# A change to a kernel

A Trainium2 kernel in raw Bass. Each change is traced through the code before it is run; then its result is given, and at the end why.

## The inputs

From the reference program:

~~~python
kernel_name = 'mk_prb_d2_jaxref_r8_1b3f9f'
~~~

The reference program's inputs, by name, type and shape:

~~~text
L0_attn_seq: float32 [4, 256, 256]
L0_attn_w_norm: float32 [256]
L0_attn_w_qkv: float32 [256, 6144]
L0_attn_w_out: float32 [2048, 256]
L0_attn_pm: float32 [2, 32, 16, 64]
L0_ffn_weight: float32 [256, 256]
L0_ffn_bias: float32 [256]
L0_ffn_ln_gamma: float32 [256]
L0_ffn_ln_beta: float32 [256]
L1_attn_w_qkv: float32 [2560, 256]
L1_attn_w_o: float32 [256, 2048]
L1_ffn_w_fc: float32 [1024, 256]
L1_ffn_w_proj: float32 [256, 1024]
~~~

## The kernel

This version passes the check below. Parts that the changes do not touch are left out, as marked.

~~~python
from contextlib import ExitStack
import numpy as np
import concourse.bass as bass
from concourse import mybir
F32 = mybir.dt.float32
F32R = mybir.dt.float32r
BF16 = mybir.dt.bfloat16
ALU = mybir.AluOpType
ACT = mybir.ActivationFunctionType
AX = mybir.AxisListType
P = 128
B, SEQ, DIM = 4, 256, 256
KC = DIM // P
H, DH = 32, 64
HKV = 4
HG = H // HKV
HC = H * DH // P
QKV1 = (H + 2 * HKV) * DH
FF = 4 * DIM
THETA = 10000.0
EPS_LN, EPS_BIT = 1e-5, 1e-6
EPS_RMS = float(np.finfo(np.float32).eps)
MAGIC = 1.5 * 2.0 ** 23
MASKED = -1e30
WQ0_PIECES = 4
RING = 6
ITS = B * HKV
UNITS = 6
N_UNITS = ITS * UNITS
C_ID, C_MASK, C_EVEN, C_ONE, C_QC = (P * i for i in range(5))
C_QS, C_KC, C_KS, C_ALL = (C_QC + SEQ * i for i in range(1, 5))
def constants():
# ... lines 33 to 39 left out
    ang = np.arange(SEQ, dtype=np.float32)[None] * np.tile(inv, P // inv.size)[:, None]
# ... lines 41 to 47 left out
ORDER = ([("wq0T", j) for j in range(HC // 2)] + [("yT0", b) for b in range(B)]
# ... lines 49 to 51 left out
RING_QKV = 3
assert len(ORDER) % RING == 0
UNIT = {key: n for n, key in enumerate(ORDER)}
RELEASES = {"yT0": "act", "ffn0T": "act", "wq0T": "act", "score0": "dve", "qkvT": "dve", "probT0": "act",
            "out0": "dve", "fcT": "act", "yT1": "dve"}
HI = {u: sum(w in ("qkvT", "yT1") for w, _ in ORDER[:n + 1]) for u, n in UNIT.items()}
def released(engine, n):
    return sum(RELEASES[what] == engine for what, _ in ORDER[:n + 1])
def build(nc, seq, w_qkv0, w_out0, pm, w_ffn0, bias0, w_qkv1, w_o1, w_fc, w_proj, vec, const, out):
    with ExitStack() as ctx:
        def sb(name, shape, dt=F32):
            return ctx.enter_context(nc.sbuf_tensor(name, shape, dt))
        def sem(name):
            return ctx.enter_context(nc.semaphore(name))
        bank = [ctx.enter_context(nc.psum_tensor(f"bank{i}", [P, 512], F32)) for i in range(8)]
# ... lines 67 to 89 left out
        def at(name, offset, shape, dt=F32):
            ends[0] = max(ends[0], offset + 4 * int(np.prod(shape[1:])))
            return nc.alloc_sbuf_tensor_at(name, shape, dt, offset=base + offset)
        K = 1024
        y0 = at("y0", 0, [P, B, 2, DIM])
        qkvT = [at(f"qkvT_{w}", 20 * K * i, [P, KC, QKV1], F32R) for i, w in enumerate(("hi", "lo"))]
        xT = [at(f"xT_{w}", 40 * K + 8 * K * i, [P, KC, B * SEQ], F32R) for i, w in enumerate(("hi", "lo"))]
        fcT = at("fcT", 56 * K, [P, KC, FF], F32R)
        projT = at("projT", 64 * K, [P, FF // P, DIM], F32R)
        woT = [at(f"woT_{w}", 72 * K + 16 * K * i, [P, HC, DIM], F32R) for i, w in enumerate(("hi", "lo"))]
        blk_v = at("blk_v", 72 * K, [P, HC * 68])
        small = at("small", 77 * K, [P, 4, 2 * H * B])
        probT0 = at("probT0", 81 * K, [2 * H + 1, B * P])
        xrT = at("xrT", 83 * K, [P, KC, B * P])
        wout0 = at("wout0", 88 * K, [P, HC, DIM])
        wq0 = at("wq0", 104 * K, [P, KC, H * DH])
        y1 = at("y1", 104 * K, [P, B, 2, DIM])
        ffn_h = [at(f"ffn_h{t}", k * K, [P, FF]) for t, k in enumerate((104, 112, 108, 116, 128, 132, 112, 116))]
        oT = [[at(f"oT{i}_{w}", k * K + 4 * K * j, [P, 4, SEQ], F32R) for j, w in enumerate(("hi", "lo"))]
              for i, k in enumerate((112, 64))]
        nat_qkv = at("nat_qkv", 120 * K, [P, QKV1 // P, DIM])
        qT = [at(f"qT{i}", 120 * K + 8 * K * i, [P, HG, SEQ], F32R) for i in range(2)]
        raw = at("raw", 136 * K, [P, 2, 512])
        hT = [[at(f"hT{i}_{w}", 140 * K + 8 * K * i + 4 * K * j, [P, FF // P, P], F32R) for j, w in enumerate(("hi", "lo"))]
              for i in range(2)]
        prob = [at(f"prob{i}", 140 * K + 2 * K * i, [P, 512]) for i in range(3)]
        probT = [at(f"probT_{w}", k * K, [P, 4, 512], F32R) for w, k in (("hi", 104), ("lo", 146))]
        yT_full = at("yT_full", 156 * K, [P, B, 512])
        split = [at(f"split_{w}", 156 * K + 4 * K * i, [P, 2, 2, SEQ], F32R) for i, w in enumerate(("hi", "lo"))]
        nat_proj = at("nat_proj", 164 * K, [P, 2, FF])
        rope_a = at("rope_a", 164 * K, [P, 2, 512])
        rope_b = at("rope_b", 168 * K, [P, 2, 512])
        nat_fc = at("nat_fc", 180 * K, [P, FF // P, DIM])
        nat_o = at("nat_o", 172 * K, [P, 2, H * DH])
        kT = [at(f"kT{i}", k * K, [P, HKV, 2, SEQ], F32R) for i, k in enumerate((172, 56))]
        turned = at("turned", 180 * K, [P, 2, 512])
        v = [at(f"v{i}", 188 * K + 4 * DH * 33 * i, [P, 33 * DH], F32R) for i in range(2)]
        nat_ffn0 = at("nat_ffn0", 172 * K, [P, 2, DIM])
        ffn0T = at("ffn0T", 174 * K, [P, KC, DIM], F32R)
        pmn = at("pmn", 176 * K, [H, 2, 2, 2, DH])
        wq0T = at("wq0T", 140 * K, [P, 4, 512])
        m0 = at("m0", 148 * K, [2 * H + 1, DIM])
# ... lines 132 to 140 left out
        full_done, x_hi = sem("full_done"), sem("x_hi")
        hi_done = sem("hi_done")
        root_in, root_out = sem("root_in"), sem("root_out")
        const_done = sem("const_done")
        y0_done, y1_done = sem("y0_done"), sem("y1_done")
        sum_in, sum_out = sem("sum_in"), sem("sum_out")
        tern0, tern_fc, tern_proj = sem("tern0"), sem("tern_fc"), sem("tern_proj")
        lo0_done, y1_last = sem("lo0_done"), sem("y1_last")
        proj_full, proj_copied = sem("proj_full"), sem("proj_copied")
        zeroed, pm_full, blk_done = sem("zeroed"), sem("pm_full"), sem("blk_done")
        gT_done, g_T = sem("gT_done"), sem("g_T")
        g_mm, g_done, m_full, m_done = sem("g_mm"), sem("g_done"), sem("m_full"), sem("m_done")
        e_in, e_out, prob0 = sem("e_in"), sem("e_out"), sem("prob0")
        f_fac, f_fc, f_gelu, f_norm, f_y, f_T, f_hi, f_lo, f_out, f_add = (
            sem("f_" + n) for n in ("fac", "fc", "gelu", "norm", "y", "T", "hi", "lo", "out", "add"))
        sh_full, sh_hi, sh_done = sem("sh_full"), sem("sh_hi"), sem("sh_done")
        full = {6: sem("full6"), 7: sem("full7")}
        out_full, out_added = sem("out_full"), sem("out_added")
        v_zero = sem("v_zero")
        raw_done, rope_done, split_done = sem("raw_done"), sem("rope_done"), sem("split_done")
        turn_landed = [sem(f"turn_landed{i}") for i in range(2)]
        placed = [sem(f"placed{i}") for i in range(2)]
        s_full, s_max, s_exp, t_full, t_hi, t_lo, pv_done = (sem(n) for n in
                                                             ("s_full", "s_max", "s_exp", "t_full", "t_hi", "t_lo", "pv_done"))
        v_hi, v_done, rs_done, s_norm, o_hi, o_done = sem("v_hi"), sem("v_done"), sem("rs_done"), sem("s_norm"), sem("o_hi"), sem("o_done")
        stored = sem("stored")
        block = ctx.enter_context(nc.Block())
        BANK_O, BANK_OUT = 4, 5
        def of_batch(it):
            return it // HKV, it % HKV
        def fills_at(it, u):
            b, g = of_batch(it)
            if u == 5 and it + 2 < ITS:
                return [("q", it + 2, 0)]
            if u == 0 and it + 1 < ITS:
                return [("q", it + 1, 1)]
            if u == 4 and g == 1 and b + 1 < B:
                return [("k", b + 1)]
            if u == 4 and g == 2 and b + 1 < B:
                return [("v", b + 1)]
            return []
        PREPARE_STEPS = {5: [("k", 0)], 6: [("q", 0, 0)], 8: [("v", 0)], 9: [("q", 0, 1)], 11: [("q", 1, 0)]}
        FILL = ([f for step in sorted(PREPARE_STEPS) for f in PREPARE_STEPS[step]]
                + [f for it in range(ITS) for u in range(UNITS) for f in fills_at(it, u)])
        PLACE = {f: (6 + n % 2, n // 2) for n, f in enumerate(FILL)}
        BLOCKS = [f for f in FILL if f[0] != "v"]
        BLOCK = {f: n for n, f in enumerate(BLOCKS)}
        def moves(n):
            return 8 if BLOCKS[n][0] == "k" else 4
        def has_landed(engine, n):
            engine.wait_ge(placed[n % 2], 16 * sum(moves(m) for m in range(n % 2, n + 1, 2)))
        def rotated(n):
            return 2 * n + 1
        def filled_by(engine, f):
            b, n = PLACE[f]
            engine.wait_ge(full[b], n + 1)
            return bank[b]
        def emptied(engine, f):
            if f[0] == "v":
                engine.wait_ge(v_done, f[1] + 1)
            else:
                engine.wait_ge(raw_done, BLOCK[f] + 1)
        def unit_heads(u):
            c, h = ((1, 0), (1, 2), (0, 0), (0, 4), (1, 4), (1, 6))[u]
            return c, 2 if c else 4, h, P * (1 + c)
        def unit_columns(u):
            c, heads, h, _ = unit_heads(u)
            return slice(8 * c + h, 8 * c + h + heads)
        GROUPS = ((0, 1), (2,), (3,), (4, 5))
        GROUP_OF = {u: i for i, us in enumerate(GROUPS) for u in us}
        GROUP_AT = {4: (0, 0), 5: (0, 1), 0: (-1, 2), 2: (-1, 3)}
        def group_at(n):
            it, u = n // UNITS, n % UNITS
            if u not in GROUP_AT:
                return None
            back, i = GROUP_AT[u]
            return (it + back, i) if 0 <= it + back < ITS else None
        def group_place(it, i):
            c, j = unit_heads(GROUPS[i][0])[0], 2 * (i // 2)
            return [w[:, j:j + 2, P * c:P * c + P] for w in oT[it % 2]]
        def group_bank():
            return bank[BANK_O][:, 0:2 * P].rearrange("p (j q) -> p j q", q=P)
        def v_blocks(par):
            return v[par][:, 0:32 * DH].rearrange("p (g c w z d) -> p g c w z d", g=HKV, c=2, w=2, z=2)
        TILES = 8
        ALONE = 5
        STEPS = TILES + 4
        SHADE = [("qkvT", j) for j in range(RING_QKV, QKV1 // 256)] + [("woT", j) for j in range(HC // 2)]
        SHADE_EARLY = {2: (4,), 3: (7,), 4: (10,), 5: (13, 14)}
        SHADE_LATE = {0: (0, 1), 1: (2, 3), 2: (5, 6), 3: (8, 9), 4: (11, 12)}
        def hidden_bank(t, half):
            return bank[2 if half and t >= ALONE else 4]
        def shade_places(n):
            what, j = SHADE[n]
            src = bank[6 + n % 2][:, :].rearrange("p (k n) -> p k n", k=2)
            if what == "qkvT":
                return [w[:, :, 256 * j:256 * j + 256] for w in qkvT], src
            return [w[:, 2 * j:2 * j + 2, :] for w in woT], src
        def norm1(engine, b):
            for t in (2 * b, 2 * b + 1):
                ins = engine.tensor_scalar(y1[:, b, t % 2, :], x[:, b, t % 2, :], mv[:, t, 0:1], tok[:, 0, t:t + 1],
                                           ALU.subtract, ALU.mult)
            return ins
        @block.sync
        def _(sp):
            sp.dma_start(cst[:, 0:C_QC], const[:, 0:C_QC]).then_inc(ld["cst"], 16)
            for w in range(2):
                for d in range(2):
                    sp.dma_start(pmn[:, w, :, d, :], pm[w, :, 0:2, :]).then_inc(ld["pm"], 16)
            wq0_cols = w_qkv0.rearrange("(c p) n -> p c n", p=P)
            piece = H * DH // WQ0_PIECES
            for i in range(WQ0_PIECES):
                sp.dma_start(wq0[:, :, piece * i:piece * i + piece],
# ... lines 254 to 265 left out
            def turn_halves(n):
                sp.wait_ge(raw_done, n + 1)
                if n >= 2:
                    sp.wait_ge(rope_done, rotated(n - 2))
                d = DH // 2
                for at_row in range(0, P, DH):
                    lower, upper = slice(at_row, at_row + d), slice(at_row + d, at_row + DH)
                    sp.dma_start(turned[lower, n % 2, :], raw[upper, n % 2, :]).then_inc(turn_landed[n % 2], 16)
                    sp.dma_start(turned[upper, n % 2, :], raw[lower, n % 2, :]).then_inc(turn_landed[n % 2], 16)
            def place_heads(n):
                what, *which = BLOCKS[n]
                sp.wait_ge(split_done, n + 1)
                if what == "q":
                    it, half = which
                    if it >= 2:
                        sp.wait_ge(s_full, (it - 2) * UNITS + 3 * half + 3)
                else:
                    b = which[0]
                    if b >= 2:
                        sp.wait_ge(s_full, (b - 1) * HKV * UNITS)
                for w in range(2):
                    for s in range(2):
                        src = split[s][DH * w:DH * w + DH, n % 2, :, :].bitcast(F32)
                        if what == "q":
                            sp.dma_start(qT[it % 2][DH * s:DH * s + DH, 4 * half + w:4 * half + 4:2, :].bitcast(F32), src).then_inc(placed[n % 2], 16)
                        else:
                            for z in range(2):
                                sp.dma_start(kT[b % 2][DH * z:DH * z + DH, w:HKV:2, s, :].bitcast(F32), src).then_inc(placed[n % 2], 16)
            turn_halves(0)
            for n in range(len(BLOCKS)):
                if n + 1 < len(BLOCKS):
                    turn_halves(n + 1)
                place_heads(n)
# ... lines 299 to 306 left out
        def _(act):
            act.dma_start(vecs[:, :, :], vec).then_inc(ld["vec"], 16)
            act.dma_start(m0[2 * H:2 * H + 1, :], bias0.rearrange("(a n) -> a n", a=1)).then_inc(ld["bias"], 16)
            def unit(what, j=0):
                n = UNIT[(what, j)]
                act.wait_ge(filled, n + 1)
                return bank[n % RING]
            act.wait_ge(zeroed, 3)
            act.wait_ge(pm_full, 1)
            ps = bank[6][:, 0:4 * H].rearrange("p (w j c s) -> p w s c j", w=2, j=2, s=2)
            for w, blk in enumerate((blk_k, blk_v)):
                own = blk[:, :].rearrange("p (c n) -> p c n", n=68)
                for s in range(2):
                    rows = slice(DH * s, DH * s + DH)
                    ins = nc.scalar.activation(own[rows, :, 2 * s:2 * s + 2], ps[rows, w, s, :, :], ACT.Copy)
            ins.then_inc(blk_done, 1)
            for j in range(HC // 2):
                ps = unit("wq0T", j)
                if j >= 4:
                    act.wait_ge(g_mm, j - 3)
                nc.scalar.activation(wq0T[:, j % 4, :], ps[:, :], ACT.Copy).then_inc(rel["act"], 1)
            act.wait_ge(ld["vec"], 16)
            for b in range(B):
# ... lines 330 to 342 left out
            def fc_T(j):
                ps = unit("fcT", j)
                nc.scalar.activation(fcT[:, :, 256 * j:256 * j + 256], ps[:, :].rearrange("p (k n) -> p k n", k=KC),
                                     ACT.Identity, bias=neg_magic[:, 0:1]).then_inc(rel["act"], 1)
# ... lines 347 to 350 left out
            def qkv_hi(j):
                ps = unit("qkvT", j)
                nc.scalar.activation(qkvT[0][:, :, 256 * j:256 * j + 256], ps[:, :].rearrange("p (k n) -> p k n", k=KC),
                                     ACT.Copy).then_inc(hi_done, 1)
            def y1_hi(b):
                ps = unit("yT1", b)[:, :].rearrange("p (k e t) -> p k t e", k=KC, e=2)
                for k in range(KC):
                    ins = nc.scalar.activation(xT[0][:, k, SEQ * b:SEQ * b + SEQ].rearrange("p (t e) -> p t e", e=2),
                                               ps[:, k, :, :], ACT.Copy)
                ins.then_inc(hi_done, 1)
            for what, j in ORDER[UNIT[("fcT", 2)]:UNIT[("yT1", 2)]]:
                if what == "fcT":
                    fc_T(j)
                elif what == "probT0":
                    ps = unit("probT0")
                    nc.scalar.activation(probT0[0:2 * H, :], ps[0:2 * H, :], ACT.Copy).then_inc(rel["act"], 1)
                elif what == "qkvT":
                    qkv_hi(j)
                elif what == "yT1":
                    y1_hi(j)
            def copies(fills):
                for f in fills:
                    if f[0] == "v":
                        continue
                    n = BLOCK[f]
                    ps = filled_by(act, f)
                    if n >= 2:
                        act.wait_ge(rope_done, rotated(n - 2))
                    nc.scalar.activation(raw[:, n % 2, :], ps[:, :], ACT.Copy).then_inc(raw_done, 1)
            def gelu(t):
                act.wait_ge(f_fc, t + 1)
                for half in range(2):
                    ins = nc.scalar.activation(ffn_h[t][:, 512 * half:512 * half + 512],
                                               bank[2 * (t % 2) + half][:, :], ACT.Gelu, scale=ffac[:, t, 0:1])
                ins.then_inc(f_gelu, 1)
            def hidden_hi(t, half):
                if 0 <= t < TILES:
                    act.wait_ge(f_T, 2 * t + half + 1)
                    nc.scalar.activation(hT[t % 2][0][:, 4 * half:4 * half + 4, :],
                                         hidden_bank(t, half)[:, :].rearrange("p (k n) -> p k n", k=4),
                                         ACT.Copy).then_inc(f_hi, 1)
            def hidden_y(t):
                act.wait_ge(f_norm, t + 1)
                nc.scalar.activation(ffn_h[t][:, :], ffn_h[t][:, :], ACT.Identity, bias=ffac[:, t, 4:5],
                                     scale=ffac[:, t, 3:4]).then_inc(f_y, 1)
            def proj_hi(j):
                act.wait_ge(proj_full, j + 1)
                nc.scalar.activation(projT[:, 2 * j:2 * j + 2, :], bank[4 + j % 2][:, :].rearrange("p (k n) -> p k n", k=2),
                                     ACT.Identity, bias=neg_magic[:, 0:1]).then_inc(proj_copied, 1)
            def shade_hi(units):
                for n in units:
                    act.wait_ge(sh_full, n + 1)
                    (hi, _), src = shade_places(n)
                    nc.scalar.activation(hi, src, ACT.Copy).then_inc(sh_hi, 1)
            nc.scalar.activation(table_use[:, 0:1], neg_magic[:, :], ACT.Gelu)
            act.wait_ge(f_fac, 1)
            for step in range(STEPS):
                hidden_hi(step - 3, 0)
                if 0 <= step - 2 < TILES:
                    hidden_y(step - 2)
                copies(PREPARE_STEPS.get(step - 1, ()))
                shade_hi(SHADE_EARLY.get(step, ()))
                if step == 2:
# ... lines 414 to 417 left out
                    gelu(step)
                if step == 1:
                    y1_hi(2)
                    y1_hi(3)
                if step == 2:
                    proj_hi(2)
                    proj_hi(3)
                shade_hi(SHADE_LATE.get(step, ()))
            def probs(n):
                it, u = n // UNITS, n % UNITS
                if n >= 3:
                    act.wait_ge(t_full, n - 2)
                act.wait_ge(s_max, n + 1)
                _, heads, _, wide = unit_heads(u)
                first = unit_columns(u).start
                for j in range(heads):
                    ins = nc.scalar.activation(prob[n % 3][:, wide * j:wide * j + wide], bank[n % 2][:, wide * j:wide * j + wide],
                                               ACT.Exp, bias=neg_max[it % 2][:, first + j:first + j + 1],
                                               accum_out=sums[it % 2][:, first + j:first + j + 1])
                ins.then_inc(s_exp, 1)
            def probs_T(n):
                act.wait_ge(t_full, n + 1)
                if n >= 4:
                    act.wait_ge(pv_done, (n - 4) // UNITS * 4 + GROUP_OF[(n - 4) % UNITS] + 1)
                nc.scalar.activation(probT[0][:, n % 4, :], bank[2 + n % 2][:, :], ACT.Copy).then_inc(t_hi, 1)
            def heads_hi(it, i):
                act.wait_ge(pv_done, it * 4 + i + 1)
                nc.scalar.activation(group_place(it, i)[0], group_bank(), ACT.Copy).then_inc(o_hi, 1)
            copies(PREPARE_STEPS.get(STEPS - 1, ()))
            nc.scalar.activation(table_use[:, 1:2], neg_magic[:, :], ACT.Exp)
            for n in range(N_UNITS + 3):
                if 2 <= n < N_UNITS + 2:
                    probs_T(n - 2)
                if n < N_UNITS:
                    probs(n)
                if group_at(n):
                    heads_hi(*group_at(n))
                if n < N_UNITS:
                    copies(fills_at(n // UNITS, n % UNITS))
        @block.gpsimd
        def _(pool):
            pool.memset(blk_k[:, :], 0.0).then_inc(zeroed, 1)
            pool.memset(blk_v[:, :], 0.0).then_inc(zeroed, 1)
            pool.wait_ge(zeroed, 2)
            pool.memset(probT0[2 * H:2 * H + 1, :], 1.0).then_inc(zeroed, 1)
            pool.wait_ge(zeroed, 3)
            for par in range(2):
                pool.memset(v[par][:, :].bitcast(F32), 0.0).then_inc(v_zero, 1)
            pool.wait_ge(zeroed, 3)
            pool.memset(neg_half[:, :, :], -0.5).then_inc(zeroed, 1)
            pool.wait_ge(zeroed, 4)
            def root(a, n):
                pool.wait_ge(root_in, n)
                pool.tensor_tensor(a, a, neg_half[:, 0:a.shape[1], 0:a.shape[2]], ALU.pow).then_inc(root_out, 1)
            def own(ins, n):
                ins.then_inc(rope_done, 1)
                pool.wait_ge(rope_done, n)
# ... lines 475 to 481 left out
            def own_done(ins):
                made[0] += 1
                own(ins, made[0])
            def rope_products(n):
                at = C_KC if BLOCKS[n][0] == "k" else C_QC
                cos, sin = (cst[:, a:a + SEQ].rearrange("p (j t) -> p j t", j=1).to_broadcast([P, 2, SEQ]) for a in (at, at + SEQ))
                whole, half, a, z = (t[:, n % 2, :].rearrange("p (j t) -> p j t", j=2) for t in (raw, turned, rope_a, rope_b))
                pool.wait_ge(raw_done, n + 1)
                pool.tensor_tensor(a, whole, cos, ALU.mult)
                pool.wait_ge(turn_landed[n % 2], 64 * (n // 2 + 1))
                own_done(pool.tensor_tensor(z, half, sin, ALU.mult))
            def rope_sums(n):
                if n >= 2:
                    has_landed(pool, n - 2)
                a, z = (t[:, n % 2, :].rearrange("p (j t) -> p j t", j=2) for t in (rope_a, rope_b))
                hi, lo = (t[:, n % 2, :, :] for t in split)
                pool.tensor_tensor(hi, a, z, ALU.add)
                own_done(pool.tensor_tensor(a, a, z, ALU.add))
                pool.tensor_tensor(lo, a, hi.bitcast(F32), ALU.subtract).then_inc(split_done, 1)
            def tile_root(t):
                root(ffac[:, t:t + 1, 1:2], t + B + 3)
# ... lines 503 to 508 left out
            tile_root(TILES - 1)
            for n in range(1, len(BLOCKS)):
                rope_products(n)
                rope_sums(n)
        @block.vector
        def _(dve):
            count = [0]
            def link(ins):
                count[0] += 1
                ins.then_inc(s_dve, 1)
                dve.wait_ge(s_dve, count[0])
            def ask(dst, src, eps):
                dve.tensor_scalar(dst, src, eps, None, ALU.add).then_inc(root_in, 1)
            def unit(what, j=0):
                n = UNIT[(what, j)]
                dve.wait_ge(filled, n + 1)
                return bank[n % RING]
            def layer_stats(tiles):
                for t in tiles:
                    ins = dve.bn_stats(stats[:, t, :], x[:, t // 2, t % 2, :])
                link(ins)
                for t in tiles:
                    ins = dve.bn_aggr(mv[:, t, :], stats[:, t, :])
                link(ins)
# ... lines 533 to 549 left out
            dve.tensor_tensor(f1, ms, c, ALU.mult).then_inc(root_in, 1)
            for n, (name, w) in enumerate((("ffn0", nat_ffn0), ("fc", nat_fc))):
                dve.wait_ge(ld[name], 16)
                ins = dve.tensor_reduce(wsum[:, n:n + 1], w[:, :, :], AX.XY, ALU.add, apply_absolute_value=True)
# ... lines 554 to 560 left out
            def ternary(w, inverse):
                link(dve.tensor_scalar(w, w, inverse, 1.0, ALU.mult, ALU.min))
                return dve.tensor_scalar(w, w, -1.0, MAGIC, ALU.max, ALU.add)
# ... lines 564 to 573 left out
            def split_yT(b):
                dve.wait_ge(full_done, b + 1)
                at = slice(SEQ * b, SEQ * b + SEQ)
                whole = yT_full[:, b, :].rearrange("p (k t) -> p k t", k=KC)
                dve.tensor_copy(xT[0][:, :, at], whole).then_inc(x_hi, 1)
                dve.wait_ge(x_hi, b + 1)
                dve.tensor_tensor(xT[1][:, :, at], whole, xT[0][:, :, at].bitcast(F32), ALU.subtract).then_inc(lo0_done, 1)
            split_yT(0)
            split_yT(1)
# ... lines 583 to 612 left out
            def qkv_lo(j):
                ps = unit("qkvT", j)
                at = slice(256 * j, 256 * j + 256)
                dve.wait_ge(hi_done, HI[("qkvT", j)])
                dve.tensor_tensor(qkvT[1][:, :, at], ps[:, :].rearrange("p (k n) -> p k n", k=KC),
                                  qkvT[0][:, :, at].bitcast(F32), ALU.subtract).then_inc(rel["dve"], 1)
            def y1_lo(b):
                ps = unit("yT1", b)[:, :].rearrange("p (k e t) -> p k t e", k=KC, e=2)
                dve.wait_ge(hi_done, HI[("yT1", b)])
                for k in range(KC):
                    at = slice(SEQ * b, SEQ * b + SEQ)
                    ins = dve.tensor_tensor(xT[1][:, k, at].rearrange("p (t e) -> p t e", e=2), ps[:, k, :, :],
                                            xT[0][:, k, at].bitcast(F32).rearrange("p (t e) -> p t e", e=2), ALU.subtract)
                ins.then_inc(rel["dve"], 1)
            for j in range(2):
                qkv_lo(j)
            for what, b in ORDER[UNIT[("out0", 0)]:UNIT[("yT1", 2)]]:
                if what == "qkvT":
                    qkv_lo(b)
                elif what == "yT1":
                    y1_lo(b)
                else:
                    ps = unit("out0", b)
                    dve.tensor_tensor(x[:, b, :, :], x[:, b, :, :], ps[:, :].rearrange("p (e n) -> p e n", e=2),
# ... lines 637 to 652 left out
            def hidden_stats(t):
                dve.wait_ge(f_gelu, t + 1)
                dve.bn_stats(fstat[:, t, 0:6], ffn_h[t][:, 0:512])
                link(dve.bn_stats(fstat[:, t, 6:12], ffn_h[t][:, 512:1024]))
                link(dve.bn_aggr(fmv[:, t, :], fstat[:, t, :]))
                fm, fv = fmv[:, t, 0:1], fmv[:, t, 1:2]
                ask(ffac[:, t, 1:2], fv, EPS_BIT)
                link(dve.reciprocal(ffac[:, t, 2:3], fv))
                link(dve.tensor_tensor(ffac[:, t, 2:3], ffac[:, t, 2:3], fv, ALU.mult))
            def hidden_factors(t):
                dve.wait_ge(root_out, t + B + 3)
                link(dve.tensor_scalar(ffac[:, t, 3:4], ffac[:, t, 1:2], ffac[:, t, 2:3], wscale[:, 2:3], ALU.mult, ALU.mult))
                dve.tensor_scalar(ffac[:, t, 4:5], ffac[:, t, 3:4], fmv[:, t, 0:1], -1.0, ALU.mult, ALU.mult).then_inc(f_norm, 1)
            def hidden_lo(t, half):
                dve.wait_ge(f_hi, 2 * t + half + 1)
                dve.tensor_tensor(hT[t % 2][1][:, 4 * half:4 * half + 4, :], hidden_bank(t, half)[:, :].rearrange("p (k n) -> p k n", k=4),
                                  hT[t % 2][0][:, 4 * half:4 * half + 4, :].bitcast(F32), ALU.subtract).then_inc(f_lo, 1)
            def ffn_add(t):
                dve.wait_ge(f_out, t + 1)
                dve.tensor_tensor(x[:, t // 2, t % 2, :], x[:, t // 2, t % 2, :], bank[5][:, 0:DIM],
                                  ALU.add).then_inc(f_add, 1)
            def values(b):
                if b == 0:
                    dve.wait_ge(v_zero, 2)
                val = filled_by(dve, ("v", b))[:, :].rearrange("p (c g d) -> p c g d", c=2, g=HKV)
                hi, lo = (v_blocks(b % 2)[:, :, :, w, 1, :].rearrange("p g c d -> p c g d") for w in range(2))
                dve.tensor_copy(hi, val).then_inc(v_hi, 1)
                dve.wait_ge(v_hi, b + 1)
                dve.tensor_tensor(lo, val, hi.bitcast(F32), ALU.subtract).then_inc(v_done, 1)
            def new_values(fills):
                for what, *which in fills:
                    if what == "v":
                        values(*which)
            def shade_lo(units):
                for n in units:
                    dve.wait_ge(sh_hi, n + 1)
                    (hi, lo), src = shade_places(n)
                    dve.tensor_tensor(lo, src, hi.bitcast(F32), ALU.subtract).then_inc(sh_done, 1)
            for step in range(STEPS):
                t = step - 3
# ... lines 693 to 701 left out
                shade_lo(SHADE_EARLY.get(step, ()))
                new_values(PREPARE_STEPS.get(step - 1, ()))
                if 0 <= t < TILES:
                    hidden_lo(t, 1)
                if 1 <= step <= TILES:
                    hidden_factors(step - 1)
                if t >= 1:
                    ffn_add(t - 1)
                shade_lo(SHADE_LATE.get(step, ()))
            def maxima(n):
                dve.wait_ge(s_full, n + 1)
                _, heads, _, _ = unit_heads(n % UNITS)
                dve.tensor_reduce(neg_max[n // UNITS % 2][:, unit_columns(n % UNITS)],
                                  bank[n % 2][:, :].rearrange("p (h k) -> p h k", h=heads),
                                  AX.X, ALU.max, negate=True).then_inc(s_max, 1)
            def normalise(n):
                dve.wait_ge(s_exp, n + 1)
                _, heads, _, wide = unit_heads(n % UNITS)
                own = unit_columns(n % UNITS)
                par = n // UNITS % 2
                dve.reciprocal(rsum[par][:, own], sums[par][:, own]).then_inc(rs_done, 1)
                dve.wait_ge(rs_done, n + 1)
                share = rsum[par][:, own].rearrange("p (h k) -> p h k", k=1).to_broadcast([P, heads, wide])
                a = prob[n % 3][:, :].rearrange("p (h k) -> p h k", h=heads)
                dve.tensor_tensor(a, a, share, ALU.mult).then_inc(s_norm, 1)
            def probs_lo(n):
                dve.wait_ge(t_hi, n + 1)
                hi, lo = (w[:, n % 4, :] for w in probT)
                dve.tensor_tensor(lo, bank[2 + n % 2][:, :], hi.bitcast(F32), ALU.subtract).then_inc(t_lo, 1)
            def heads_lo(it, i):
                dve.wait_ge(o_hi, it * 4 + i + 1)
                hi, lo = group_place(it, i)
                dve.tensor_tensor(lo, group_bank(), hi.bitcast(F32), ALU.subtract).then_inc(o_done, 1)
            def add_out(b):
                dve.wait_ge(out_full, b + 1)
                dst = x[:, b, :, :]
                dve.tensor_tensor(dst, dst, bank[BANK_OUT][:, :].rearrange("p (e n) -> p e n", e=2), ALU.add).then_inc(out_added, 1)
            for n in range(N_UNITS + 3):
                if n < N_UNITS:
                    maxima(n)
                if 1 <= n < N_UNITS + 1:
                    normalise(n - 1)
                if 2 <= n < N_UNITS + 2:
                    probs_lo(n - 2)
                if group_at(n):
                    heads_lo(*group_at(n))
                if n < N_UNITS:
                    new_values(fills_at(n // UNITS, n % UNITS))
                if n % (HKV * UNITS) == UNITS - 1 and n >= HKV * UNITS:
                    add_out(n // (HKV * UNITS) - 1)
            add_out(B - 1)
        @block.tensor
        def _(pe):
            def ring(what, j=0):
                n = UNIT[(what, j)]
                if n >= RING:
                    engine = RELEASES[ORDER[n - RING][0]]
                    pe.wait_ge(rel[engine], released(engine, n - RING))
                return bank[n % RING]
            def transposes(ps, blocks):
                for j, a in enumerate(blocks):
                    ins = pe.transpose(ps[:, P * j:P * j + P], a, ident)
                return ins
# ... lines 765 to 772 left out
            def g_products(j):
                pe.wait_ge(rel["act"], released("act", UNIT[("wq0T", j)]))
                for c in (2 * j, 2 * j + 1):
                    ins = pe.matmul(bank[6][0:2 * H, 0:DIM], blk_k[:, 64 * c:64 * c + 64], wq0T[:, j % 4, DIM * (c % 2):DIM * (c % 2) + DIM],
                                    start=c == 0, stop=c == HC - 1)
                ins.then_inc(g_mm, 1)
# ... lines 779 to 814 left out
            def qkv_T(j):
                ps = ring("qkvT", j)
                transposes(ps, [nat_qkv[:, c, P * k:P * k + P] for k in range(KC) for c in (2 * j, 2 * j + 1)]).then_inc(filled, 1)
# ... lines 818 to 833 left out
            def out_0(b):
# ... lines 835 to 838 left out
                for e in range(2):
                    o = ps[:, DIM * e:DIM * e + DIM]
                    p = probT0[:, P * b:P * b + P] if e else cst[0:2 * H + 1, C_EVEN:C_EVEN + P]
                    pe.matmul(o, p, m0[:, :], start=True, stop=False)
                    for k in range(KC):
# ... lines 844 to 848 left out
            def y1_T(b):
                ps = ring("yT1", b)
                if b < B - 1:
                    pe.wait_ge(y1_done, b + 1)
                else:
                    pe.wait_ge(y1_last, 1)
                transposes(ps, [y1[:, b, e, P * k:P * k + P] for k in range(KC) for e in range(2)]).then_inc(filled, 1)
            for what, j in ORDER[UNIT[("out0", 0)]:UNIT[("yT1", 2)]]:
                if what == "out0":
                    out_0(j)
                elif what == "qkvT":
                    qkv_T(j)
                else:
                    y1_T(j)
            def fc(t):
                if t >= 2:
                    pe.wait_ge(f_gelu, t - 1)
                col = SEQ * (t // 2) + t % 2
                for half in range(2):
                    n = 0
                    for k in range(KC):
                        for s in range(2):
                            ins = pe.matmul(bank[2 * (t % 2) + half][:, :], xT[s][:, k, col:col + 2 * P - 1:2],
                                            fcT[:, k, 512 * half:512 * half + 512], start=n == 0, stop=n == 3)
                            n += 1
                ins.then_inc(f_fc, 1)
            def hidden_T(t, half):
                pe.wait_ge(f_y, t + 1)
                if t == ALONE and half == 1:
                    pe.wait_ge(f_gelu, TILES)
                elif t > ALONE:
                    pe.wait_ge(f_lo, 2 * t + half - 1)
                elif t or half:
                    pe.wait_ge(f_lo, 2 * t + half)
                transposes(hidden_bank(t, half), [ffn_h[t][:, P * k:P * k + P] for k in range(4 * half, 4 * half + 4)]).then_inc(f_T, 1)
            def proj(t):
                pe.wait_ge(f_lo, 2 * t + 2)
                if t >= 1:
                    pe.wait_ge(f_add, t)
                n = 0
                for k in range(FF // P):
                    for s in range(2):
                        ins = pe.matmul(bank[5][:, 0:DIM], hT[t % 2][s][:, k, :], projT[:, k, :],
                                        start=n == 0, stop=n == 2 * FF // P - 1)
                        n += 1
                ins.then_inc(f_out, 1)
            def shade_T(n):
                if n >= 2:
                    pe.wait_ge(sh_done, n - 1)
                what, j = SHADE[n]
                if what == "qkvT":
                    blocks = [nat_qkv[:, c, P * k:P * k + P] for k in range(KC) for c in (2 * j, 2 * j + 1)]
                else:
                    pe.wait_ge(ld["o"], 16)
                    blocks = [nat_o[:, k, P * c:P * c + P] for c in (2 * j, 2 * j + 1) for k in range(2)]
                transposes(bank[6 + n % 2], blocks).then_inc(sh_full, 1)
            W = [(0, 0), (1, 0), (0, 1)]
            def next_place(f):
                at = FILL.index(f)
                if at >= 2:
                    emptied(pe, FILL[at - 2])
                return PLACE[f][0]
            def project_heads(f, b, cols):
                place = next_place(f)
                for j in range(2):
                    i = 0
                    for s, w in W:
                        for k in range(KC):
                            at = cols + P * j
                            ins = pe.matmul(bank[place][:, SEQ * j:SEQ * j + SEQ], qkvT[w][:, k, at:at + P],
                                            xT[s][:, k, SEQ * b:SEQ * b + SEQ], start=i == 0, stop=i == 5)
                            i += 1
                ins.then_inc(full[place], 1)
            def project_values(f, b):
                place = next_place(f)
                cols = (H + HKV) * DH
                for c in range(2):
                    i = 0
                    for s, w in W:
                        for k in range(KC):
                            at = SEQ * b + P * c
                            ins = pe.matmul(bank[place][:, 256 * c:256 * c + 256], xT[s][:, k, at:at + P],
                                            qkvT[w][:, k, cols:cols + HKV * DH], start=i == 0, stop=i == 5)
                            i += 1
                ins.then_inc(full[place], 1)
            def fill(fills):
                for f in fills:
                    if f[0] == "q":
                        b, g = of_batch(f[1])
                        project_heads(f, b, HG * DH * g + 4 * DH * f[2])
                    elif f[0] == "k":
                        project_heads(f, f[1], H * DH)
                    else:
                        project_values(f, f[1])
            pe.wait_ge(rel["act"], released("act", len(ORDER) - 1))
            pe.wait_ge(rel["dve"], released("dve", UNIT[("yT1", 0)]))
            def proj_T(j):
                if j == 0:
                    pe.wait_ge(tern_proj, 1)
                if j < 2:
                    pe.wait_ge(rel["dve"], released("dve", len(ORDER) - 1))
                else:
                    pe.wait_ge(proj_copied, j - 1)
                transposes(bank[4 + j % 2], [nat_proj[:, k, P * c:P * c + P] for c in (2 * j, 2 * j + 1)
                                             for k in range(2)]).then_inc(proj_full, 1)
            for step in range(STEPS):
# ... lines 955 to 978 left out
                for n in SHADE_LATE.get(step, ()):
                    shade_T(n)
                if step == min(PREPARE_STEPS):
                    pe.wait_ge(sh_done, len(SHADE))
                fill(PREPARE_STEPS.get(step, ()))
            def scores(n):
                it, u = n // UNITS, n % UNITS
                b, g = of_batch(it)
                if u == 0 or u == 3:
                    has_landed(pe, BLOCK["q", it, u // 3])
                if u == 0 and g == 0:
                    has_landed(pe, BLOCK["k", b])
                if n >= 2:
                    pe.wait_ge(s_exp, n - 1)
                elif n == 0:
                    pe.wait_ge(f_gelu, TILES)
                ps = bank[n % 2]
                c, heads, h, keys = unit_heads(u)
                for j in range(heads):
                    for s in range(2):
                        pe.matmul(ps[:, keys * j:keys * j + keys], qT[it % 2][:, h + j, P * c:P * c + P], kT[b % 2][:, g, s, 0:keys],
                                  start=j == 0 and s == 0, stop=False, skip_group_check=True)
                diag = ps[:, :].rearrange("p (h k) -> p h k", h=heads)[:, :, P * c:P * c + P]
                pe.matmul(diag, ident_b[:, :], mask_b[:, 0:heads, :], start=False, stop=True,
                          skip_group_check=True).then_inc(s_full, 1)
            def prob_T(n):
                pe.wait_ge(s_norm, n + 1)
                if n >= 2:
                    pe.wait_ge(t_lo, n - 1)
                transposes(bank[2 + n % 2], [prob[n % 3][:, P * j:P * j + P] for j in range(4)]).then_inc(t_full, 1)
            def heads_out(it, i):
                b, g = of_batch(it)
                units = [it * UNITS + u for u in GROUPS[i]]
                pe.wait_ge(t_lo, units[-1] + 1)
                if it * 4 + i:
                    pe.wait_ge(o_done, it * 4 + i)
                if g == 0 and i == 0:
                    emptied(pe, ("v", b))
                chunks = len(GROUPS[i])
                m, last = 0, 2 * 3 * chunks - 1
                for odd in range(2):
                    for k in range(chunks):
                        for w, s in W:
                            z = 2 * ((2 * g + k) * 2 + w) + 1 - odd
                            if chunks == 1:
                                p = probT[s][:, units[0] % 4, :].rearrange("p (h q) -> p h q", q=P)[:, odd:4:2, :]
                            else:
                                at_unit = units[0] % 4
                                p = probT[s][:, at_unit:at_unit + 2, P * (2 * odd + k):P * (2 * odd + k) + P]
                            ins = pe.matmul(group_bank(), v[b % 2][:, DH * z:DH * z + P], p, start=m == 0, stop=m == last)
                            m += 1
                ins.then_inc(pv_done, 1)
            def project_out(it, half):
                b, g = of_batch(it)
                pe.wait_ge(o_done, it * 4 + 2 + 2 * half)
                if g == 0 and half == 0:
                    if b == 0:
                        pe.wait_ge(f_add, TILES)
                    else:
                        pe.wait_ge(out_added, b)
                for e in range(2):
                    for s, w in W:
                        for j in (2 * half, 2 * half + 1):
                            first = g == 0 and half == 0 and e == 0 and (s, w) == (0, 0) and j == 0
                            final = g == HKV - 1 and half == 1 and e == 1 and (s, w) == (0, 1) and j == 3
                            ins = pe.matmul(bank[BANK_OUT][:, DIM * e:DIM * e + DIM], oT[it % 2][s][:, j, e:e + 2 * P - 1:2],
                                            woT[w][:, 4 * g + j, :], start=first, stop=final, skip_group_check=True)
                if g == HKV - 1 and half == 1:
                    ins.then_inc(out_full, 1)
            pe.wait_ge(const_done, 1)
            for n in range(N_UNITS + 3):
                it, u = n // UNITS, n % UNITS
                if n < N_UNITS:
                    scores(n)
                if 2 <= n < N_UNITS + 2:
                    prob_T(n - 2)
                if group_at(n):
# ... lines 1056 to 1061 left out
_INS = ["L0_attn_seq", "L0_attn_w_qkv", "L0_attn_w_out", "L0_attn_pm", "L0_ffn_weight", "L0_ffn_bias",
        "L1_attn_w_qkv", "L1_attn_w_o", "L1_ffn_w_fc", "L1_ffn_w_proj"]
_VECS = ["L0_ffn_ln_gamma", "L0_ffn_ln_beta", "L0_attn_w_norm"]
def kernel(**inputs):
# ... lines 1066 to 1069 left out
    for name in _INS:
        a = np.ascontiguousarray(inputs[name])
        arrays[f"in_{name}_dram"] = a
        args.append(nc.dram_tensor(f"in_{name}_dram", a.shape, mybir.dt.from_np(a.dtype), kind="ExternalInput").ap())
    arrays["vec_dram"] = np.ascontiguousarray(np.stack([np.asarray(inputs[n]).reshape(KC, P) for n in _VECS]).transpose(2, 0, 1))
    args.append(nc.dram_tensor("vec_dram", (P, len(_VECS), KC), F32, kind="ExternalInput").ap())
    arrays["const_dram"] = constants()
    args.append(nc.dram_tensor("const_dram", (P, C_ALL), F32, kind="ExternalInput").ap())
    args.append(nc.dram_tensor("out_0_dram", (B, SEQ, DIM), F32, kind="ExternalOutput").ap())
# ... lines 1079 to 1082 left out
~~~

## The check

Each version is built for the chip and then run in the instruction-level simulator with its race detector on. The run must end, and the outputs must be finite and agree with the reference within bounds. A version can fail by a data race, a semaphore race, a deadlock, NaN or inf, wrong values, a read of memory that it has not written, or a refusal by the build. The simulator fills memory that was never written with NaN and refuses most reads of bytes that still belong to an earlier tile.

## Change 1, to the kernel above

~~~diff
--- before.py
+++ after.py
@@ -165,7 +165,7 @@
         v_hi, v_done, rs_done, s_norm, o_hi, o_done = sem("v_hi"), sem("v_done"), sem("rs_done"), sem("s_norm"), sem("o_hi"), sem("o_done")
         stored = sem("stored")
         block = ctx.enter_context(nc.Block())
-        BANK_O, BANK_OUT = 4, 5
+        BANKS_O, BANK_OUT = (4, 7), 5
         def of_batch(it):
             return it // HKV, it % HKV
         def fills_at(it, u):
@@ -182,7 +182,9 @@
         PREPARE_STEPS = {5: [("k", 0)], 6: [("q", 0, 0)], 8: [("v", 0)], 9: [("q", 0, 1)], 11: [("q", 1, 0)]}
         FILL = ([f for step in sorted(PREPARE_STEPS) for f in PREPARE_STEPS[step]]
                 + [f for it in range(ITS) for u in range(UNITS) for f in fills_at(it, u)])
-        PLACE = {f: (6 + n % 2, n // 2) for n, f in enumerate(FILL)}
+        PREPARED = sum(map(len, PREPARE_STEPS.values()))
+        BANK_OF = [6 + n % 2 if n < PREPARED else 6 for n in range(len(FILL))]
+        PLACE = {f: (BANK_OF[n], BANK_OF[:n].count(BANK_OF[n])) for n, f in enumerate(FILL)}
         BLOCKS = [f for f in FILL if f[0] != "v"]
         BLOCK = {f: n for n, f in enumerate(BLOCKS)}
         def moves(n):
@@ -218,8 +220,8 @@
         def group_place(it, i):
             c, j = unit_heads(GROUPS[i][0])[0], 2 * (i // 2)
             return [w[:, j:j + 2, P * c:P * c + P] for w in oT[it % 2]]
-        def group_bank():
-            return bank[BANK_O][:, 0:2 * P].rearrange("p (j q) -> p j q", q=P)
+        def group_bank(i):
+            return bank[BANKS_O[i % 2]][:, 0:2 * P].rearrange("p (j q) -> p j q", q=P)
         def v_blocks(par):
             return v[par][:, 0:32 * DH].rearrange("p (g c w z d) -> p g c w z d", g=HKV, c=2, w=2, z=2)
         TILES = 8
@@ -442,7 +444,7 @@
                 nc.scalar.activation(probT[0][:, n % 4, :], bank[2 + n % 2][:, :], ACT.Copy).then_inc(t_hi, 1)
             def heads_hi(it, i):
                 act.wait_ge(pv_done, it * 4 + i + 1)
-                nc.scalar.activation(group_place(it, i)[0], group_bank(), ACT.Copy).then_inc(o_hi, 1)
+                nc.scalar.activation(group_place(it, i)[0], group_bank(i), ACT.Copy).then_inc(o_hi, 1)
             copies(PREPARE_STEPS.get(STEPS - 1, ()))
             nc.scalar.activation(table_use[:, 1:2], neg_magic[:, :], ACT.Exp)
             for n in range(N_UNITS + 3):
@@ -731,7 +733,7 @@
             def heads_lo(it, i):
                 dve.wait_ge(o_hi, it * 4 + i + 1)
                 hi, lo = group_place(it, i)
-                dve.tensor_tensor(lo, group_bank(), hi.bitcast(F32), ALU.subtract).then_inc(o_done, 1)
+                dve.tensor_tensor(lo, group_bank(i), hi.bitcast(F32), ALU.subtract).then_inc(o_done, 1)
             def add_out(b):
                 dve.wait_ge(out_full, b + 1)
                 dst = x[:, b, :, :]
@@ -905,8 +907,9 @@
             W = [(0, 0), (1, 0), (0, 1)]
             def next_place(f):
                 at = FILL.index(f)
-                if at >= 2:
-                    emptied(pe, FILL[at - 2])
+                earlier = [e for e in FILL[:at] if PLACE[e][0] == PLACE[f][0]]
+                if earlier:
+                    emptied(pe, earlier[-1])
                 return PLACE[f][0]
             def project_heads(f, b, cols):
                 place = next_place(f)
@@ -1010,8 +1013,12 @@
                 b, g = of_batch(it)
                 units = [it * UNITS + u for u in GROUPS[i]]
                 pe.wait_ge(t_lo, units[-1] + 1)
-                if it * 4 + i:
-                    pe.wait_ge(o_done, it * 4 + i)
+                if it * 4 + i >= 2:
+                    pe.wait_ge(o_done, it * 4 + i - 1)
+                elif i == 1:
+                    for f in FILL[:PREPARED]:
+                        if PLACE[f][0] == BANKS_O[1]:
+                            emptied(pe, f)
                 if g == 0 and i == 0:
                     emptied(pe, ("v", b))
                 chunks = len(GROUPS[i])
@@ -1025,7 +1032,7 @@
                             else:
                                 at_unit = units[0] % 4
                                 p = probT[s][:, at_unit:at_unit + 2, P * (2 * odd + k):P * (2 * odd + k) + P]
-                            ins = pe.matmul(group_bank(), v[b % 2][:, DH * z:DH * z + P], p, start=m == 0, stop=m == last)
+                            ins = pe.matmul(group_bank(i), v[b % 2][:, DH * z:DH * z + P], p, start=m == 0, stop=m == last)
                             m += 1
                 ins.then_inc(pv_done, 1)
             def project_out(it, half):
~~~

### Trace

1. The diff, hunk by hunk.
   - `BANK_O` becomes `BANKS_O = (4, 7)`.
   - `PLACE` is rebuilt from `PREPARED` and `BANK_OF`: prepared fills alternate banks 6 and 7, later fills use bank 6. This sets the `full[6]`/`full[7]` counts.
   - `group_bank(i)` selects bank 4 or 7 by `i % 2`.
   - `heads_hi`, `heads_lo` and the matmul in `heads_out` pass `i`.
   - `next_place` waits for the latest earlier fill in the same bank (`raw_done` or `v_done`).
   - `heads_out` waits for `o_done` one lower, and group 1 of `it` 0 waits for the bank 7 fills to be emptied.

2. The new tables by hand. `PREPARE_STEPS` sorted gives k0, q(0,0), v0, q(0,1), q(1,0), so `PREPARED` is 5 and their banks are 6, 7, 6, 7, 6. Index 5 is q(1,1) at `it` 0, u 0, then q(2,0) at u 5, q(2,1) at `it` 1 u 0, k1 at u 4, q(3,0) at u 5. All of these are in bank 6. `PLACE` counts: k0 (6,0), q00 (7,0), v0 (6,1), q01 (7,1), q10 (6,2), q11 (6,3). Each fill increments `full[place]` once, and `filled_by` waits for count + 1, so the numbers agree.

3. Does any bank 6 fill overwrite unread data? The list `earlier` for q11 ends in q10, so PE waits for `raw_done >= 4` (BLOCK: k0 0, q00 1, q01 2, q10 3). For v0 it ends in k0; for q01 in q00; for q10 in v0, giving `v_done >= 1`. A middle trip: v1 at `it` 2, u 4 follows q(3,1) and waits for its `raw_done`; q(4,0) at u 5 waits for `v_done >= 2`. `v_done` follows DVE's second read of the bank, and ACT's single copy raises `raw_done` itself. The write and both kinds of reader are ordered on every trip, down to the last q(15,1).

4. Can a `full[6]` wait be met by a wrong increment? Only PE raises it, and the fill after f waits for f's consumer, which itself passed its wait on f. The count cannot run past an unserved wait.

5. Does the stronger wait close a cycle? The tightest case is consecutive units: a fill at u 5 (iteration n), then u 0 (n + 1). PE at n + 1 needs ACT's `copies` of iteration n. Before it, ACT needs `probs_T(n-2)`, `probs(n)` and `heads_hi(*group_at(n))`, all served by PE at iteration n or earlier and by DVE at n or earlier. The copy of block m also needs `rope_done >= rotated(m-2)`, which is products of m-2; Pool reaches that after `rope_sums(m-3)`, which needs `has_landed(m-5)`.

6. Continue on SP: `place_heads(m-5)` follows `turn_halves(m-4)`, needing `raw_done` of block m-4, already copied. Its `s_full` wait is old: q(2,1) needs 6 scores and is filled after unit 6 is scored; k(2) needs 24 and is filled in `it` 5. For q11 at n = 0 the prior q10 is copied before ACT's loop by `copies(PREPARE_STEPS.get(STEPS - 1, ()))`, since STEPS - 1 = 11. For v followed by q, DVE's `new_values` of u 4 depends on PE up to that iteration. The order of the fill within the PE iteration is in lines 1056 to 1061, left out; every needed event lies in an earlier iteration, provided that call has the index of its iteration as ACT's has. No cycle appears.

7. The output groups. With q = 4·it + i, the sequence is q = 0, 1, 2, … and bank parity is q mod 2, since four groups make an even period. `heads_out` for q ≥ 2 waits for `o_done >= q - 1`, so groups 0 to q-2 are done. For q = 2 that is `o_done >= 1`: group 0, the earlier owner of bank 4. For q = 4 (`it` 1, i 0) it is 3: group 2, bank 4. For q = 63 it is 62: group 61, bank 7. `o_done` follows DVE's read, which waited for `o_hi`, which followed ACT's read. Both readers of the reused bank are finished.

8. First uses. q = 0 takes no wait, in bank 4. Its last user was `hidden_T(7, 0)`, and PE's `proj` of tile 7 waits for `f_lo >= 16`, after ACT's and DVE's reads. The step-loop calls are partly left out, but `project_out` needs `f_add` 8, so they occur; bank 4 is unaltered there. q = 1 loops over q00 and q01, waiting for `raw_done >= 2` and `>= 3`. No v is prepared in bank 7, so DVE has no read pending there. Shade use of bank 7 ended at `pe.wait_ge(sh_done, len(SHADE))`. Closed.

9. Can two engines meet in one bank? The Trainium skill, on PSUM, says that two engines on one bank and quadrant collide even at different columns. PE writing q in one bank while ACT or DVE reads q-1 is in the other bank. ACT's hi of q+1 beside DVE's lo of q is also on separate banks. In the loop, fills hold 6 alone, scores 0 and 1, transposes 2 and 3, output 5. Nothing else printed uses 7. Accumulation is clean: `start=m == 0` clears only its own bank, and no other open group is there.

10. What did the old `o_done` wait protect besides the bank?
    - `oT` readers: `project_out` has its own `o_done >= it * 4 + 2 + 2 * half`.
    - `oT` rewriting: `heads_hi(it+2, i)` waits for that group's `pv_done`. The skill's PSUM page says MATMULs start and complete in program order, so an earlier `project_out(it)` has finished reading; its call site is left out but its text is unchanged.
    - `probT`: `probs_T` waits for `pv_done` of the group using that slot, and `heads_out` still waits for `t_lo`.
    - `v[0]`: `values(2)` at `it` 6 follows DVE's `heads_lo` of q = 15, which implies `pv_done` 16.

11. `pv_done` may now be one ahead while ACT waits for the earlier group. The waits are `wait_ge`, PE alone increments it, and each threshold still means that group completed. `o_hi` and `o_done` likewise have one incrementing engine each, in order.

12. Operands and names: bank 7 has the same `[P, 512]` F32 shape as bank 4, the slice is 256 columns, and readers are ACT and DVE. All three printed `group_bank` calls carry `i`; `BANK_O` has no printed use left. No SBUF grows.

13. Forecast: a pass. The riskiest access is the group 1 matmul into bank 7, closed at first by `emptied(pe, f)` for q00 and q01 and later by `pe.wait_ge(o_done, it * 4 + i - 1)`. The remaining doubt lies in the left-out PE loop lines.

Verdict before the run: it passes the check (chance of passing: 90 in 100).

### Result

The version passed the check. It also gave the right result on a Trainium2 chip.

## Why change 1 passed

A near version failed with a data race:

~~~text
PsumBankConflict: PSUM bank conflict (core 0): Activation READ(bank4) and the earlier PE WRITE(bank4) both use PSUM bank 4, partitions 0-31, and nothing orders them: the earlier instruction is PE instruction #664 and engine Activation is only synchronized with PE instructions through #649.
Prior Instruction I-4326 :  PE Matmult out=[dt.float32@bank4_set+256:[[512, 128], [1, 256]]] in=[dt.float32r@probT_lo_89_set+1152:[[2048, 128], [256, 2], [1, 128]], dt.float32r@v0_101_set:[[2112, 128], [1, 128]]] start_tensor_calc=False stop_tensor_calc=True tile_size=(128, 128) tile_position=(0, 0)  update:S[pv_done]++1
[cut]
~~~

From that version to this one:

~~~diff
--- before.py
+++ after.py
@@ -166,5 +166,5 @@
         stored = sem("stored")
         block = ctx.enter_context(nc.Block())
-        BANK_O, BANK_OUT = 4, 5
+        BANKS_O, BANK_OUT = (4, 7), 5
         def of_batch(it):
             return it // HKV, it % HKV
@@ -183,5 +183,7 @@
         FILL = ([f for step in sorted(PREPARE_STEPS) for f in PREPARE_STEPS[step]]
                 + [f for it in range(ITS) for u in range(UNITS) for f in fills_at(it, u)])
-        PLACE = {f: (6 + n % 2, n // 2) for n, f in enumerate(FILL)}
+        PREPARED = sum(map(len, PREPARE_STEPS.values()))
+        BANK_OF = [6 + n % 2 if n < PREPARED else 6 for n in range(len(FILL))]
+        PLACE = {f: (BANK_OF[n], BANK_OF[:n].count(BANK_OF[n])) for n, f in enumerate(FILL)}
         BLOCKS = [f for f in FILL if f[0] != "v"]
         BLOCK = {f: n for n, f in enumerate(BLOCKS)}
@@ -220,6 +222,5 @@
             return [w[:, j:j + 2, P * c:P * c + P] for w in oT[it % 2]]
         def group_bank(i):
-            half = 2 * P * (i % 2)
-            return bank[BANK_O][:, half:half + 2 * P].rearrange("p (j q) -> p j q", q=P)
+            return bank[BANKS_O[i % 2]][:, 0:2 * P].rearrange("p (j q) -> p j q", q=P)
         def v_blocks(par):
             return v[par][:, 0:32 * DH].rearrange("p (g c w z d) -> p g c w z d", g=HKV, c=2, w=2, z=2)
@@ -907,6 +908,7 @@
             def next_place(f):
                 at = FILL.index(f)
-                if at >= 2:
-                    emptied(pe, FILL[at - 2])
+                earlier = [e for e in FILL[:at] if PLACE[e][0] == PLACE[f][0]]
+                if earlier:
+                    emptied(pe, earlier[-1])
                 return PLACE[f][0]
             def project_heads(f, b, cols):
@@ -1014,4 +1016,8 @@
                 if it * 4 + i >= 2:
                     pe.wait_ge(o_done, it * 4 + i - 1)
+                elif i == 1:
+                    for f in FILL[:PREPARED]:
+                        if PLACE[f][0] == BANKS_O[1]:
+                            emptied(pe, f)
                 if g == 0 and i == 0:
                     emptied(pe, ("v", b))
~~~

The weak place is `pe.wait_ge(o_done, it * 4 + i - 1)`, which lets PE write group q while ACT and DVE may still be reading group q-1. The line that makes this safe is `return bank[BANKS_O[i % 2]][:, 0:2 * P]...`: neighbouring groups lie in banks 4 and 7, and the wait ensures group q-2, the previous owner of the same bank, has been read by both.

The near version had the same wait but split bank 4 into halves. Its message shows the PE write at `bank4_set+256`, the odd half, updating `pv_done`, against an ACT read of bank 4 that was synchronized only through PE #649, not #664. The one-chunk access on slot 2 of `probT_lo` (offset 1152 = 2 · 512 + 128), with `v0` as the other operand, fits group 1; the reader is likely `heads_hi` for group 0.

The rule is in the message and in the Trainium skill's PSUM page: two engines conflict by bank and 32-partition quadrant, even on disjoint columns.

Taking bank 7 adds a duty to free it. Later fills go to bank 6 alone, `next_place` waits for the last fill in the same bank, and group 1 calls `emptied(pe, f)` for the two prepared fills in bank 7 (`raw_done` 2 and 3).

The trace in hindsight. The forecast was right. Steps 7 and 9 decided it: reuse of a bank is held back to group q-2, and neighbouring groups never share a bank. Steps 2, 3 and 8 cover the other half, the freeing of bank 7. Recounted, the fill banks 6, 7, 6, 7, 6, the waits `raw_done` 4, 2 and 3, and `o_done` 1, 3 and 62 all hold.



Steps 5, 6, 8 and 10 leaned in part on left-out PE lines (the fill and `project_out` call sites, the step loop). The passing simulator run settles the deadlock doubt for that build, and the separate chip run gave the right result.

To carry over. When a PSUM buffer is doubled so that one engine may write while others read, check that the two copies lie in different banks or different 32-partition quadrants, not column halves of one bank, and that every earlier user of the newly taken bank is waited for or moved away.
